# A change to a kernel

A Trainium2 kernel in raw Bass. Each change is traced through the code before it is run; then its result is given, and at the end why.

## The inputs

From the reference program:

~~~python
kernel_name = 'mk_perceiver_d2_seqx_r8_8c9abf'
~~~

The reference program's inputs, by name, type and shape:

~~~text
x: float32 [8, 32, 512]
ctx_4096: float32 [8, 512, 512]
L0_xattn_W_lin1: float32 [64, 256]
L0_xattn_b_lin1: float32 [64]
L0_xattn_W_lin2: float32 [64, 256]
L0_xattn_b_lin2: float32 [64]
L0_xattn_W_conv1: float32 [32, 64]
L0_xattn_W_conv2: float32 [64, 64]
L0_xattn_W_conv3: float32 [32, 128]
L0_attn_Wq: float32 [512, 4096]
L0_attn_bq: float32 [4096]
L0_attn_Wk: float32 [512, 4096]
L0_attn_bk: float32 [4096]
L0_attn_Wv: float32 [512, 4096]
L0_attn_bv: float32 [4096]
L0_attn_Wo: float32 [4096, 512]
L0_attn_bo: float32 [512]
L0_attn_gq: float32 [4096]
L0_attn_gk: float32 [4096]
L0_ffn_U1: float32 [512, 128]
L0_ffn_V1: float32 [128, 2752]
L0_ffn_U2: float32 [1376, 128]
L0_ffn_V2: float32 [128, 512]
L0_ffn_b1: float32 [2752]
L0_ffn_b2: float32 [512]
L1_xattn_Wq: float32 [512, 512]
L1_xattn_Wk: float32 [512, 128]
L1_xattn_Wv: float32 [512, 128]
L1_xattn_Wo: float32 [512, 512]
L1_attn_Lambda_ri: float32 [64, 2]
L1_attn_p_ri: float32 [64, 2]
L1_attn_q_ri: float32 [64, 2]
L1_attn_Vc_ri: float32 [64, 64, 2]
L1_attn_Ct_ri: float32 [1, 64, 2]
L1_attn_Bp: float32 [64, 1]
L1_attn_D: float32 [1]
L1_attn_log_step: float32 [1]
L1_ffn_w1: float32 [1792, 512]
L1_ffn_mean_w1: float32 [1792, 512]
L1_ffn_w2: float32 [512, 1792]
L1_ffn_mean_w2: float32 [512, 1792]
L1_ffn_w3: float32 [1792, 512]
L1_ffn_mean_w3: float32 [1792, 512]
~~~

## The kernel

This version passes the check below. Parts that the changes do not touch are left out, as marked.

~~~python
from contextlib import ExitStack
import numpy as np
import concourse.bass as bass
from concourse import mybir
F32 = mybir.dt.float32
F16 = mybir.dt.float16
BF16 = mybir.dt.bfloat16
I32 = mybir.dt.int32
ALU = mybir.AluOpType
ACT = mybir.ActivationFunctionType
AX = mybir.AxisListType
P = 128
B, C, N = 8, 32, 512
ROWS = B * C
RT = ROWS // P
KC = N // P
QB = P // C
METHODS = 4
WIN = 10
NUM_BITS = 10
CONSTANTS = ("ident", "identb", "iota", "headmask", "mask", "mask0", "times", "kvmask")
class Steps:
    def __init__(self, eng, sem, base=0):
        self.eng, self.sem, self.base, self.n = eng, sem, base, 0
    def __call__(self, ins):
        self.n += 1
        ins.then_inc(self.sem, 1)
        self.eng.wait_ge(self.sem, self.base + self.n)
# ... lines 29 to 38 left out
class Scope:
# ... lines 40 to 46 left out
    def sb(self, name, shape, dt=F32):
        return self.stack.enter_context(self.nc.sbuf_tensor(f"{self.name}_{name}", shape, dt))
    def ps(self, name, shape):
        bank = self.stack.enter_context(self.nc.psum_tensor(f"{self.name}_{name}", [P, N], F32))
        seen = bank[0:shape[0], 0:int(np.prod(shape[1:]))]
        if len(shape) == 3:
            return seen.rearrange("p (a b) -> p a b", b=shape[2])
        if len(shape) == 4:
            return seen.rearrange("p (a b c) -> p a b c", b=shape[2], c=shape[3])
        return seen
    def sem(self, name):
        handle = self.nc.alloc_semaphore(f"{self.name}_{name}")
        USED.append(handle)
        return handle
def phase_setup(nc, T, D):
    with Scope(nc, "setup") as s:
        loaded = s.sem("loaded")
        with nc.Block() as block:
            @block.sync
            def _(sp):
                sp.dma_start(T["x"][:], D["x"].rearrange("b c n -> (b c) n").rearrange("(t p) n -> p t n", p=P)).then_inc(loaded, 16)
                for name in CONSTANTS:
                    sp.dma_start(T[name][:], D[name]).then_inc(loaded, 16)
                sp.wait_ge(loaded, 16 * (1 + len(CONSTANTS)))
            @block.vector
            def _(dve):
                nc.vector.memset(T["ones"][:], 1.0)
def phase_layernorm(nc, T, name):
    with Scope(nc, name) as s:
# ... lines 76 to 82 left out
        step, var_ready, std_ready, xn_ready, turn_ready = (s.sem(n) for n in ("step", "var", "std", "xn", "turn"))
        with nc.Block() as block:
            @block.vector
            def _(dve):
# ... lines 87 to 90 left out
                nc.vector.tensor_scalar(var[:], mv[:, :, 1], 1e-5, None, ALU.add).then_inc(var_ready, 1)
# ... lines 92 to 94 left out
                for t in range(RT):
                    nc.vector.tensor_scalar(T["xn"][:, t, :], T["x"][:, t, :], mv[:, t, 0:1], rstd[:, t:t + 1],
                                            ALU.subtract, ALU.mult).then_inc(xn_ready, 1)
# ... lines 98 to 100 left out
            def _(act):
                act.wait_ge(var_ready, 1)
                nc.scalar.activation(std[:], var[:], ACT.Sqrt).then_inc(std_ready, 1)
                act.wait_ge(turn_ready, 2)
                nc.scalar.copy(T["xnT"][:, :, P:2 * P], turned[1][:].rearrange("p (c r) -> p c r", c=KC))
            @block.tensor
            def _(pe):
                for t in range(RT):
                    pe.wait_ge(xn_ready, t + 1)
                    for c in range(KC):
                        last = nc.tensor.transpose(turned[t][:, c * P:(c + 1) * P], T["xn"][:, t, c * P:(c + 1) * P], T["ident"][:])
                    last.then_inc(turn_ready, 1)
def phase_sort(nc, T, D):
    with Scope(nc, "sort") as s:
        rows = s.sb("rows", [C, N])
        low = s.sb("low", [C, 2])
        high = s.sb("high", [C, 2])
# ... lines 118 to 123 left out
        BT = B * KC
        S = s.sb("S", [P, 3, METHODS, BT], I32)
        S2 = s.sb("S2", [P, 3, METHODS, BT], I32)
        flip = s.sb("flip", [P, 2 * BT], I32)
        diff = s.sb("diff", [P, 2 * BT], I32)
        turn = s.sb("turn", [P, 2 * BT], I32)
        key = s.sb("key", [P, METHODS * BT], I32)
        keyHi = s.sb("keyHi", [P, METHODS * BT], I32)
# ... lines 132 to 139 stand in the diff
        tri = s.sb("tri", [P, P])
# ... lines 141 to 147 stand in the diff
            @block.sync
            def _(sp):
                for c in range(3):
                    sp.dma_start(rows[c * B:(c + 1) * B, :], D["ctx_4096"][:, c, :]).then_inc(loaded, 16)
                sp.dma_start(pts[:], D["pts"].rearrange("p (c t) -> p c t", t=KC)).then_inc(loaded, 16)
                sp.wait_ge(low_ready, 1)
                sp.dma_start(low_d.rearrange("(c k) -> c k", k=2), low[0:3 * B, :]).then_inc(low_out, 16)
                sp.wait_ge(low_out, 16)
                sp.dma_start(lowB[:], bass.AP(low_d.tensor, 0, [[0, P], [2, 3 * B], [1, 2]])).then_inc(low_in, 16)
# ... lines 157 to 160 left out
                for m in range(METHODS):
                    sp.dma_start(keysB[:, m * w:(m + 1) * w],
                                 bass.AP(keys_d.tensor, m * w, [[0, P], [1, w]])).then_inc(keys_in, 16)
            @block.gpsimd
            def _(pool):
                nc.gpsimd.memset(tri[:], 1.0).then_inc(lstep, 1)
                pool.wait_ge(lstep, 1)
                nc.gpsimd.affine_select(out=tri[:], in_=tri[:], compare_op=ALU.is_gt, fill=0.0, base=0,
                                        pattern=[[-1, P]], channel_multiplier=1).then_inc(tri_ready, 1)
            @block.tensor
            def _(pe):
                pe.wait_ge(key_ready, 1)
                nc.tensor.transpose(keyP[:], key[:].bitcast(F32), T["ident"][:]).then_inc(turned, 1)
            @block.vector
            def _(dve):
# ... lines 176 to 184 left out
                vec.tensor_scalar(low[R, 1:2], high[R, 1:2], float(2 ** NUM_BITS - 1), None, ALU.mult).then_inc(low_ready, 1)
# ... lines 186 to 235 left out
                                         op0=ALU.logical_shift_left, op1=ALU.bitwise_or).then_inc(key_ready, 1)
                dve.wait_ge(turned, 1)
                vec.tensor_copy(keyT[:], keyP[:]).then_inc(keyT_ready, 1)
                go(vec.memset(below[:], 0.0))
# ... lines 240 to 257 stand in the diff
SPAN = BLK + WIN - 1
PAD = WIN // 2
BLOCKS = -(-N // BLK)
NP = BLOCKS * BLK
# ... lines 262 to 268 stand in the diff
        turn_ready = s.sem("turn")
        with nc.Block() as block:
            @block.tensor
            def _(pe):
                for t in range(RT):
                    for c in range(KC):
                        last = nc.tensor.transpose(turned[t][:, c * P:(c + 1) * P], T[src][:, t, c * P:(c + 1) * P], T["ident"][:])
                    last.then_inc(turn_ready, 1)
            @block.vector
            def _(dve):
                dve.wait_ge(turn_ready, 1)
                nc.vector.tensor_copy(T[dst][:, :, 0:P], turned[0][:].rearrange("p (c r) -> p c r", c=KC))
            @block.scalar
            def _(act):
                act.wait_ge(turn_ready, 2)
                nc.scalar.copy(T[dst][:, :, P:2 * P], turned[1][:].rearrange("p (c r) -> p c r", c=KC))
def phase_order(nc, T, D, src, srcT, W, name):
    with Scope(nc, name) as s:
# ... lines 287 to 293 stand in the diff
            s.sem(n) for n in ("piece", "place", "used", "out", "step"))
        feat_out, feat_in, pad_step = s.sem("featout"), s.sem("featin"), s.sem("pad")
        ext, F4 = W["ext"], W["F4"]
        MT = METHODS * KC
        with nc.Block() as block:
            @block.sync
            def _(sp):
                sp.dma_start(feat_d.rearrange("(t p n) -> p t n", p=P, n=N), T[src][:]).then_inc(feat_out, 16)
                sp.wait_ge(feat_out, 16)
                for m in range(METHODS):
                    sp.dma_start(F4[m * C:(m + 1) * C, :, 0:N], feat_d.rearrange("(b c n) -> c b n", c=C, n=N)).then_inc(feat_in, 16)
                sp.wait_ge(feat_in, 16 * METHODS)
            @block.gpsimd
            def _(pool):
                nc.gpsimd.memset(F4[:, :, N:NP], 0.0)
                nc.gpsimd.memset(ext[:, :, 0:PAD], 0.0)
                pool.wait_ge(order_out, B + 2)
                nc.gpsimd.tensor_copy(ext[:, :, PAD + N:EXT], ext[:, :, PAD + N - 1:PAD + N].to_broadcast([P, B, EXT - PAD - N]))
            @block.vector
            def _(dve):
                vec = nc.vector
                with dve.Fori(0, B // 2) as pair:
                    go = Steps(dve, step, pair * 8)
                    for u in range(2):
# ... lines 318 to 324 left out
                        for m in range(METHODS):
                            for t in range(KC):
                                i = m * KC + t
                                dve.wait_ge(place_used, pair * (2 * MT) + (u * MT + i + 1))
                                vec.tensor_scalar(place[i % RING][:], W["iota"][:],
                                                  T["rank"][:, bass.ds((b * KC) + (m * B * KC + t), 1)], None,
                                                  ALU.is_equal).then_inc(place_ready, 1)
            @block.tensor
            def _(pe):
                pe.sem_inc(place_used, RING)
# ... lines 335 to 348 left out
            def _(act):
                act.sem_inc(order_out, 2)
                with act.Fori(0, B // 2) as pair:
                    for u in range(2):
                        act.wait_ge(place_used, pair * (2 * MT) + (RING + (u + 1) * MT))
                        nc.scalar.copy(ext[:, bass.ds(pair * 2 + u, 1), PAD:PAD + N],
                                       ordered[u][:].unsqueeze(1)).then_inc(order_out, 1)
def phase_window_weights(nc, T, D, W, which, O, name):
    perm = PERM[which]
    G = O // C
    PER = P // O
    NG = B // PER
    ext, F4 = W["ext"], W["F4"]
    with Scope(nc, name) as s:
# ... lines 363 to 375 left out
        loaded, made, split, done, copied, own_made, own_copied, step = (
            s.sem(n) for n in ("loaded", "made", "split", "done", "copied", "ownmade", "owncopied", "step"))
        rounded = s.sem("rounded")
        with nc.Block() as block:
            @block.sync
            def _(sp):
                sp.dma_start(lin[:], D[f"lin{which}"]).then_inc(loaded, 16)
                for r in range(PER):
                    sp.dma_start(convT[:, r * O:(r + 1) * O], D[f"convT{which}"]).then_inc(loaded, 16)
                sp.dma_start(bl[:], D[f"blin{which}"].rearrange("(p o) -> p o", o=1)).then_inc(loaded, 16)
            @block.tensor
            def _(pe):
# ... lines 388 to 394 left out
                pe.wait_ge(split, 1)
                i = 0
                for g in range(NG):
                    for h in range(HEADS):
                        if i >= 2:
                            pe.wait_ge(copied, i - 1)
                        for r in range(PER):
                            rows = slice(r * O, (r + 1) * O)
# ... lines 403 to 408 left out
                for g in range(NG):
                    if g >= 2:
                        pe.wait_ge(own_copied, g - 1)
                    for r in range(PER):
                        rows = slice(r * O, (r + 1) * O)
# ... lines 414 to 418 left out
            def _(dve):
# ... lines 420 to 428 left out
                    go(vec.tensor_scalar(wd[:, h, :], wp[:, O:2 * O], T["headmask"][:, h:h + 1], None, ALU.mult))
                vec.memset(W["own"][:, :, N:NP], 0.0).then_inc(split, 1)
                for g in range(NG):
                    dve.wait_ge(own_made, g + 1)
                    vec.tensor_scalar(W["own"][:, g, 0:N], cp[g % 2][:], bias[:], None, ALU.add).then_inc(own_copied, 1)
            @block.scalar
            def _(act):
                i = 0
                for g in range(NG):
                    for h in range(HEADS):
                        act.wait_ge(done, i + 1)
                        nc.scalar.copy(W["VT"][:, g, h, 0:N], vp[i % 2][:])
                        nc.scalar.copy(W["VT"][:, g, h, N:EXT], vq[i % 2][:]).then_inc(copied, 1)
                        i += 1
def phase_window_attention(nc, T, D, W, O, name):
    G = O // C
    PER = P // O
    NG = B // PER
    M = BLK * WIN
    K = HEADS * SPAN
# ... lines 449 to 456 stand in the diff
        prob = [s.sb(f"prob{u}", [M, QB, HEADS, SPAN]) for u in range(2)]
        pnorm = [s.sb(f"pnorm{u}", [M, QB, HEADS, SPAN]) for u in range(2)]
        top = [s.sb(f"top{u}", [M, HC]) for u in range(2)]
        total = [s.sb(f"total{u}", [M, HC]) for u in range(2)]
        inv = [s.sb(f"inv{u}", [M, HC]) for u in range(2)]
        probT = [s.sb(f"probT{u}", [K, QB * M]) for u in range(2)]
        vwin = [s.sb(f"vwin{u}", [P, G, HEADS, SPAN]) for u in range(2)]
        vT = [s.sb(f"vT{u}", [K, G * P]) for u in range(2)]
        H = s.sb("H", [P, G, NP * WIN])
        halves = {part: s.sb(part, [P, QB, HEADS, EXT], F16) for part in ("hi", "lo")}
# ... lines 467 to 477 left out
        (diff_ready, score_ready, sub_done, exp_done, inv_done, norm_done, win_ready, turned, copied, out_ready, added,
         top_done, sum_done, pstep, var_ready, std_ready, mult_done) = (
            s.sem(n) for n in ("diff", "score", "sub", "exp", "inv", "norm", "win", "turned", "copied", "outr", "added",
                               "top", "sum", "pstep", "var", "std", "mult"))
        def ticks(eng, body, before=None):
            for q in range(B // QB):
# ... lines 484 to 487 left out
                pairs = (BLOCKS - FIRST) // 2
                with eng.Fori(0, pairs) as j:
                    for u in range(2):
                        body(q, j * 2 + (FIRST + u), (FIRST + u) % 2)
                for t in range(FIRST + 2 * pairs, TICKS):
# ... lines 493 to 507 stand in the diff
                    f = F4[:, q * QB:(q + 1) * QB, bass.ds(k * BLK, BLK)]
                    ins = nc.gpsimd.tensor_tensor(diff[u][:], spread, f.unsqueeze(3).to_broadcast([P, QB, BLK, WIN]),
                                                  ALU.subtract)
                    if isinstance(t, int) and t == 0:
                        go = Steps(pool, pstep, q * 2 * PAD)
                        for n in range(PAD):
                            go(ins)
                            w = n + PAD
                            e0 = ext[:, q * QB:(q + 1) * QB, PAD:PAD + w]
                            last = ext[:, q * QB:(q + 1) * QB, PAD + w:PAD + w + 1]
                            own = F4[:, q * QB:(q + 1) * QB, n:n + 1]
                            go(nc.gpsimd.tensor_tensor(diff[u][:, :, n, 0:w], e0, own.to_broadcast([P, QB, w]), ALU.subtract))
                            ins = nc.gpsimd.tensor_tensor(diff[u][:, :, n, w:WIN], last.to_broadcast([P, QB, WIN - w]),
# ... lines 521 to 529 stand in the diff
                                            inv[u][:].unsqueeze(2).to_broadcast([M, HC, SPAN]), ALU.mult
                                            ).then_inc(norm_done, 1)
# ... lines 532 to 549 stand in the diff
                        for part, last in (("hi", False), ("lo", True)):
                            mm = nc.tensor.matmul(scoreP[u][:, r], diff[u][:, r].rearrange("p n i -> p (n i)"),
                                                  halves[part][:, r, :, bass.ds(k * BLK, SPAN)],
# ... lines 553 to 562 stand in the diff
                                            pe_ident[0:M, 0:M])
                    for g in range(G):
                        mm = nc.tensor.transpose(vP[u][:, g * P:(g + 1) * P], vwin[u][:, g].rearrange("p h w -> p (h w)"),
# ... lines 566 to 574 stand in the diff
                        mm = nc.tensor.matmul(outP[u][at:at + O, g, :], vT[u][:, g * P + at:g * P + at + O],
# ... lines 576 to 621 stand in the diff
            @block.vector
# ... lines 623 to 642 stand in the diff
                    go = Steps(dve, sum_done, q * BLOCKS + k)
# ... lines 644 to 661 stand in the diff
                            for c in range(WIN):
                                vec.bn_stats(stats[:, q * G + g, c, :], H[:, g, c * N:(c + 1) * N])
                            vec.tensor_reduce(best[:, q * G + g, :], H[:, g, 0:N * WIN].rearrange("p (n i) -> p n i", i=WIN),
# ... lines 665 to 675 stand in the diff
                for g in range(NG):
                    go(vec.bn_aggr(mv[:, g, :], stats[:, g].rearrange("p c k -> p (c k)")))
                vec.tensor_scalar(var[:], mv[:, :, 1], 1e-5, None, ALU.add).then_inc(var_ready, 1)
                dve.wait_ge(std_ready, 1)
# ... lines 680 to 685 left out
def phase_conv3(nc, T, D, f1, f2):
    with Scope(nc, "conv3") as s:
# ... lines 688 to 696 left out
        cleared, loaded, made, var_ready, std_ready, step = (s.sem(n) for n in ("clear", "loaded", "made", "var", "std", "step"))
        wt = D["conv3T"]
        with nc.Block() as block:
            @block.vector
            def _(dve):
# ... lines 702 to 710 left out
                vec.tensor_scalar(var[:], mv[:, :, 1], 1e-5, None, ALU.add).then_inc(var_ready, 1)
# ... lines 712 to 720 left out
            def _(act):
                act.wait_ge(var_ready, 1)
                nc.scalar.activation(std[:], var[:], ACT.Sqrt).then_inc(std_ready, 1)
            @block.sync
            def _(sp):
                sp.wait_ge(cleared, 3)
                for r in range(QB):
                    d = slice(r * C, (r + 1) * C)
                    sp.dma_start(w0[d, d], wt[0:C, :]).then_inc(loaded, 16)
                    sp.dma_start(w1[d, d], wt[C:2 * C, :]).then_inc(loaded, 16)
                    h = (r % 2) * 64
                    sp.dma_start(w2[h:h + 64, r // 2, d], wt[2 * C:4 * C, :]).then_inc(loaded, 16)
            @block.tensor
            def _(pe):
                pe.wait_ge(loaded, 16 * 3 * QB)
                for t in range(RT):
                    nc.tensor.matmul(acc[t][:], w0[:], T["xn"][:, t, :], start=True, stop=False)
                    nc.tensor.matmul(acc[t][:], w1[:], f1[:, t, :], start=False, stop=False)
                    nc.tensor.matmul(acc[t][:], w2[:, 0, :], f2[:, 2 * t, :], start=False, stop=False)
                    nc.tensor.matmul(acc[t][:], w2[:, 1, :], f2[:, 2 * t + 1, :], start=False, stop=True).then_inc(made, 1)
QH, HD = 32, 128
INNER = QH * HD
def phase_self_attention(nc, T, D):
    with Scope(nc, "attn") as s:
        wq, wk, wv = ([s.sb(f"w{n}{u}", [P, KC, HD]) for u in range(2)] for n in "qkv")
        qT, kT = (s.sb(n, [P, QH, ROWS]) for n in ("qT", "kT"))
        v = s.sb("v", [P, RT, INNER])
        bq, bk, bv, gq, gk = (s.sb(n, [P, QH]) for n in ("bq", "bk", "bv", "gq", "gk"))
# ... lines 749 to 755 stand in the diff
        with Scope(nc, "proj") as ph:
            qP, kP = ([ph.ps(f"{n}p{u}", [P, ROWS]) for u in range(2)] for n in "qk")
            vP = [ph.ps(f"vp{u}", [P, RT, HD]) for u in range(2)]
            with nc.Block() as block:
# ... lines 760 to 774 left out
                def _(pe):
# ... lines 776 to 788 left out
                                                      start=(c == 0), stop=(c == KC - 1))
                        mm.then_inc(v_made, 1)
                    for u in range(2):
                        head(u, u, 0, True)
# ... lines 793 to 798 stand in the diff
                    def head(h, u, first):
                        act.wait_ge(qk_made, h * 2 + 2)
                        if not first:
                            act.wait_ge(summed, h - 1)
                        for i, (src, bias) in enumerate(((qP, bq), (kP, bk))):
# ... lines 804 to 806 left out
                        nc.scalar.copy(v[:, :, bass.ds(h * HD, HD)], vP[u][:]).then_inc(v_used, 1)
# ... lines 808 to 813 left out
                def _(dve):
# ... lines 815 to 818 left out
                    def head(h, u):
                        dve.wait_ge(qk_made, h * 2 + 2)
                        dve.wait_ge(squared, h * 2 + 2)
                        for src, dst, bias, gain in ((qP, qT, bq, gq), (kP, kT, bk, gk)):
                            vec.tensor_scalar(dst[:, bass.ds(h, 1), :], src[u][:].unsqueeze(1), bias[:, bass.ds(h, 1)],
                                              gain[:, bass.ds(h, 1)], ALU.add, ALU.mult).then_inc(qk_used, 1)
                        vec.tensor_tensor(squares[:], squares[:], sq[u][:], ALU.add).then_inc(summed, 1)
# ... lines 826 to 829 left out
        HH = QH // 2
        with Scope(nc, "att2") as ph:
# ... lines 832 to 840 left out
            rms_made, rms_ready, root_ready, score_made, centred, exp_done, step, turned = (
                ph.sem(n) for n in ("rmsm", "rmsr", "root", "score", "centred", "exp", "step", "turned"))
            with nc.Block() as block:
                @block.tensor
                def _(pe):
                    for t in range(RT):
                        rows = slice(t * P, (t + 1) * P)
# ... lines 848 to 861 left out
                def _(dve):
# ... lines 863 to 865 left out
                    vec.tensor_scalar(rms[:], rmsP[:], 1.0 / INNER, 1e-6, ALU.mult, ALU.add).then_inc(rms_ready, 1)
# ... lines 867 to 870 left out
                    for i in range(4):
# ... lines 872 to 877 left out
                        vec.tensor_tensor(a, a, top[:, i * HH:(i + 1) * HH].unsqueeze(2).to_broadcast([P, HH, C]), ALU.subtract
                                          ).then_inc(centred, 1)
                    for i in range(4):
                        a, r = att[:, i * HH:(i + 1) * HH, :], slice(i * HH, (i + 1) * HH)
                        dve.wait_ge(exp_done, i + 1)
# ... lines 883 to 889 stand in the diff
                    nc.scalar.activation(std[:], rms[:], ACT.Sqrt).then_inc(root_ready, 1)
                    for i in range(4):
                        act.wait_ge(centred, i + 1)
# ... lines 893 to 899 stand in the diff
            bo = po.sb("bo", [P, N])
            wo_in = [po.sem(f"woin{u}") for u in range(4)]
            mixed, taken, wo_used, bo_in, ostep = (po.sem(n) for n in ("mixed", "taken", "woused", "boin", "ostep"))
            with nc.Block() as block:
                @block.sync
                def _(sp):
                    sp.dma_start(bo[:], bass.AP(D["bo"].tensor, 0, [[0, P], [1, N]])).then_inc(bo_in, 16)
                    for u in range(4):
                        sp.dma_start(wo[u][:], D["Wo"][u * P:(u + 1) * P, :]).then_inc(wo_in[u], 16)
                    with sp.Fori(0, QH // 4 - 1) as j:
                        for u in range(4):
                            sp.wait_ge(wo_used, j * 4 + (u + 1))
# ... lines 912 to 929 stand in the diff
                            mm = nc.tensor.matmul(outP[t][:], oT[:, h, t * P:(t + 1) * P], wo[h % 4][:],
                                                  start=(h == 0), stop=(h == QH - 1))
                        mm.then_inc(wo_used, 1)
# ... lines 933 to 944 stand in the diff
                    dve.wait_ge(wo_used, QH)
                    for t in range(RT):
                        go(vec.tensor_tensor(T["x"][:, t, :], outP[t][:], T["x"][:, t, :], ALU.add))
FF, RANK = 1376, 128
FCH = -(-FF // P)
def phase_lowrank_ffn(nc, T, D):
    with Scope(nc, "ffn0") as s:
# ... lines 952 to 965 left out
        loaded, p_made, p_taken, g_made, g_act, hid_ready, z_used, z_made, z_taken, o_made, step = (
            s.sem(n) for n in ("loaded", "pm", "pt", "gm", "ga", "hid", "zu", "zm", "zt", "om", "step"))
        size = [min(P, FF - j * P) for j in range(FCH)]
        with nc.Block() as block:
            @block.sync
            def _(sp):
                tail = size[-1]
                for dst, src in ((u1[:], D["U1"].rearrange("(c p) n -> p c n", p=P)), (v1[:], D["V1"]),
                                 (u2[:, 0:FCH - 1, :], D["U2"][0:(FCH - 1) * P, :].rearrange("(c p) n -> p c n", p=P)),
                                 (u2[0:tail, FCH - 1, :], D["U2"][(FCH - 1) * P:FF, :]), (v2[:], D["V2"]),
                                 (b1[:], D["b1"]), (b2[:], bass.AP(D["b2"].tensor, 0, [[0, P], [1, N]]))):
                    sp.dma_start(dst, src).then_inc(loaded, 16)
# ... lines 978 to 1001 left out
            def _(act):
                act.wait_ge(loaded, 16 * 7)
                for j in range(FCH):
                    act.wait_ge(g_made, j + 1)
                    if j >= 2:
                        act.wait_ge(hid_ready, j - 1)
                    nc.scalar.activation(act_g[j % 2][0:size[j], :], gP[j % 2][0:size[j], 0, :], ACT.Silu,
                                         bias=b1[0:size[j], 0, j:j + 1]).then_inc(g_act, 1)
            @block.vector
            def _(dve):
# ... lines 1012 to 1014 left out
                for j in range(FCH):
# ... lines 1016 to 1018 left out
                    vec.scalar_tensor_tensor(out=hid[j % 2][0:size[j], :], in0=gP[j % 2][0:size[j], 1, :],
                                             scalar=b1[0:size[j], 1, j:j + 1], in1=act_g[j % 2][0:size[j], :],
                                             op0=ALU.add, op1=ALU.mult).then_inc(hid_ready, 1)
# ... lines 1022 to 1028 left out
KVH, XD = 8, 16
REP = 4
def phase_cross_attention(nc, T, D):
    SCH = N // P
    with Scope(nc, "cross") as s:
# ... lines 1034 to 1052 left out
        mixP = s.ps("mix", [P, 2, KVH, XD])
# ... lines 1054 to 1058 left out
        with nc.Block() as block:
# ... lines 1060 to 1073 left out
            def _(pe):
# ... lines 1075 to 1094 left out
                def scores(b, u, g, first):
# ... lines 1096 to 1102 left out
                def turn(b, g, first):
                    pe.wait_ge(exp_done, b * KVH + (g + 1))
                    if not (first and g < 2):
                        pe.wait_ge(turn_taken, b * KVH + (g - 1))
                    for sc in range(SCH):
                        mm = nc.tensor.transpose(turnP[g % 2][:, sc * P:(sc + 1) * P], prob[g % 2][:, sc * P:(sc + 1) * P], T["ident"][:])
                    mm.then_inc(turned, 1)
                def mix(b, u, g, first):
# ... lines 1111 to 1140 left out
            def _(act):
                def batch(b, u, first):
# ... lines 1143 to 1146 left out
                    for g in range(KVH):
# ... lines 1148 to 1150 left out
                        nc.scalar.activation(prob[g % 2][:], scoreP[g % 2][:], ACT.Exp, bias=negtop[u][:, g:g + 1],
                                             accum_out=total[u][:, g:g + 1]).then_inc(exp_done, 1)
# ... lines 1153 to 1205 left out
def phase_state_space(nc, T, D):
    with Scope(nc, "s4") as s:
# ... lines 1208 to 1222 left out
        dr, di, mag, tmp, R = (s.sb(n, [P, N]) for n in ("dr", "di", "mag", "tmp", "R"))
# ... lines 1224 to 1234 left out
        with nc.Block() as block:
# ... lines 1236 to 1248 left out
            def _(act):
                act.wait_ge(loaded, 16 * 9)
                nc.scalar.activation(stepv[:], lstep[:], ACT.Exp).then_inc(step_ready, 1)
# ... lines 1252 to 1275 left out
            def _(dve):
                vec = nc.vector
                go = Steps(dve, go_s)
                mul, add, sub = ALU.mult, ALU.add, ALU.subtract
# ... lines 1280 to 1353 left out
def phase_binary_ffn(nc, T, D):
    WN = KC * FI
    with Scope(nc, "ffn1") as s:
        W = [s.sb(f"W{i}", [P, WN]) for i in range(3)]
        raw = [s.sb(f"raw{u}", [P, WN]) for u in range(2)]
        part = s.sb("part", [P, 3])
# ... lines 1360 to 1368 left out
        junk = s.sb("junk", [P, WN], BF16)
        with nc.Block() as block:
            @block.sync
            def _(sp):
                for i in range(3):
                    sp.dma_start(W[i][:], D[f"fmean{i}"]).then_inc(w_in[i], 16)
                    if i >= 2:
                        sp.wait_ge(w_ready, i - 1)
                    sp.dma_start(raw[i % 2][:], D[f"fw{i}"]).then_inc(w_in[i], 16)
            @block.gpsimd
            def _(pool):
                for i in range(3):
                    pool.wait_ge(w_in[i], 32)
                    nc.gpsimd.tensor_tensor(raw[i % 2][:], raw[i % 2][:], W[i][:], ALU.subtract).then_inc(subbed, 1)
# ... lines 1383 to 1443 left out
def phase_points(nc, T, D):
    with Scope(nc, "points") as s:
# ... lines 1446 to 1449 left out
        with Scope(nc, "win") as w:
            W = {"ext": w.sb("ext", [P, B, EXT]), "F4": w.sb("F4", [P, B, NP]), "iota": T["iota"]}
# ... lines 1452 to 1459 left out
                    W["own"] = v.sb("own", [P, NG, NP])
# ... lines 1461 to 1468 left out
        T = {
            "x": s.sb("x", [P, RT, N]),
            "xn": s.sb("xn", [P, RT, N]),
            "xnT": s.sb("xnT", [P, KC, ROWS]),
            "ident": s.sb("ident", [P, P]),
            "identb": s.sb("identb", [P, P], BF16),
            "ones": s.sb("ones", [P, P]),
            "iota": s.sb("iota", [P, N], F16),
            "headmask": s.sb("headmask", [P, HEADS]),
# ... lines 1478 to 1500 left out
                def _(sp):
                    sp.dma_start(D["out"].rearrange("b c n -> (b c) n").rearrange("(t p) n -> p t n", p=P), T["x"][:]).then_inc(stored, 16)
                    sp.wait_ge(stored, 16)
# ... lines 1504 to 1588 left out
~~~

## The check

Each version is built for the chip and then run in the instruction-level simulator with its race detector on. The run must end, and the outputs must be finite and agree with the reference within bounds. A version can fail by a data race, a semaphore race, a deadlock, NaN or inf, wrong values, a read of memory that it has not written, or a refusal by the build. The simulator fills memory that was never written with NaN and refuses most reads of bytes that still belong to an earlier tile.

## Change 1, to the kernel above

~~~diff
--- before.py
+++ after.py
@@ -132,8 +132,7 @@
         keyLo = s.sb("keyLo", [P, METHODS * BT], I32)
         keyT = s.sb("keyT", [P, P])
         keysB = s.sb("keysB", [P, METHODS * B * N])
-        junk = s.sb("junk", [P, N], BF16)
-        junk2 = s.sb("junk2", [P, P], BF16)
+        junk = [s.sb(f"junk{u}", [P, N], BF16) for u in range(3)]
         above = s.sb("above", [P, METHODS * B, KC])
         below = s.sb("below", [P, METHODS * B, KC])
         ties = s.sb("ties", [P, METHODS * B, KC])
@@ -141,7 +140,7 @@
         keyP = s.ps("keyP", [P, P])
         (step, loaded, low_ready, low_out, low_in, key_ready, keyT_ready, turned, keys_out, keys_in, lstep, tri_ready) = (
             s.sem(n) for n in ("step", "loaded", "low", "lowout", "lowin", "key", "keyT", "turned", "keysout", "keysin", "lstep", "tri"))
-        lstep2 = s.sem("counted")
+        counted = s.sem("counted")
         low_d = D["scratch_low"]
         keys_d = D["scratch_keys"]
         with nc.Block() as block:
@@ -240,18 +239,29 @@
                 dve.wait_ge(tri_ready, 1)
                 dve.wait_ge(keys_in, 16 * METHODS)
                 keyF = key[:].bitcast(F32)
+                PER_ROW = 3 * KC - 1
+                for u in range(3):
+                    vec.memset(junk[u][:], 0.0).then_inc(counted, 1)
                 with dve.Fori(0, METHODS * B) as mb:
-                    turn_of = Steps(dve, lstep2, mb * (3 * KC - 1))
+                    n = 0
                     for t in range(KC):
                         own = keyF[:, bass.ds(mb * KC + t, 1)]
-                        turn_of(vec.tensor_scalar(junk[:, 0:N - t * P], keysB[:, bass.ds(mb * N + t * P, N - t * P)], own,
-                                                  None, ALU.is_lt, ALU.add, accum_out=above[:, bass.ds(mb, 1), t]))
+                        dve.wait_ge(counted, mb * PER_ROW + n + 1)
+                        vec.tensor_scalar(junk[n % 3][:, 0:N - t * P], keysB[:, bass.ds(mb * N + t * P, N - t * P)], own,
+                                          None, ALU.is_lt, ALU.add, accum_out=above[:, bass.ds(mb, 1), t]).then_inc(counted, 1)
+                        n += 1
                         if t:
-                            turn_of(vec.tensor_scalar(junk[:, 0:t * P], keysB[:, bass.ds(mb * N, t * P)], own, None,
-                                                      ALU.is_le, ALU.add, accum_out=below[:, bass.ds(mb, 1), t]))
-                        turn_of(vec.scalar_tensor_tensor(out=junk2[:], in0=keysB[:, bass.ds(mb * N + t * P, P)],
-                                                         scalar=own, in1=tri[:], op0=ALU.is_equal, op1=ALU.mult,
-                                                         accum_out=ties[:, bass.ds(mb, 1), t]))
+                            dve.wait_ge(counted, mb * PER_ROW + n + 1)
+                            vec.tensor_scalar(junk[n % 3][:, 0:t * P], keysB[:, bass.ds(mb * N, t * P)], own,
+                                              None, ALU.is_le, ALU.add, accum_out=below[:, bass.ds(mb, 1), t]
+                                              ).then_inc(counted, 1)
+                            n += 1
+                        dve.wait_ge(counted, mb * PER_ROW + n + 1)
+                        vec.scalar_tensor_tensor(out=junk[n % 3][:, 0:P], in0=keysB[:, bass.ds(mb * N + t * P, P)],
+                                                 scalar=own, in1=tri[:], op0=ALU.is_equal, op1=ALU.mult,
+                                                 accum_out=ties[:, bass.ds(mb, 1), t]).then_inc(counted, 1)
+                        n += 1
+                dve.wait_ge(counted, METHODS * B * PER_ROW + 3)
                 go(vec.tensor_tensor(above[:], above[:], below[:], ALU.add))
                 go(vec.tensor_tensor(T["rank"][:].rearrange("p (a t) -> p a t", t=KC), above[:], ties[:], ALU.add))
 BLK = 12
@@ -262,7 +272,7 @@
 EXT = 528
 HEADS = 4
 PERM = ((2, 0, 3, 1), (1, 3, 0, 2))
-LAST_LAG = 3
+SCORE_LAG, SUM_LAG, TURN_LAG, OUT_LAG = 1, 2, 3, 4
 def phase_turn(nc, T, src, dst, name):
     with Scope(nc, name) as s:
         turned = [s.ps(f"turned{t}", [P, KC * P]) for t in range(RT)]
@@ -287,7 +297,7 @@
         feat_d = D[f"scratch_{name}"]
         piece = [s.sb(f"piece{u}", [P, 3, KC, C], BF16) for u in range(2)]
         rest = [s.sb(f"rest{u}", [P, KC, C]) for u in range(2)]
-        RING = 4
+        RING = 8
         place = [s.sb(f"place{u}", [P, N], BF16) for u in range(RING)]
         ordered = [s.ps(f"ordered{u}", [P, N]) for u in range(2)]
         piece_ready, place_ready, place_used, order_out, step = (
@@ -449,8 +459,8 @@
     S = QB * K
     HC = QB * HEADS
     ext, F4 = W["ext"], W["F4"]
-    TICKS = BLOCKS + LAST_LAG
-    FIRST = LAST_LAG + 2
+    TICKS = BLOCKS + OUT_LAG
+    FIRST = OUT_LAG + 3
     INV = 1.0 / float(np.sqrt(np.float32(32)))
     with Scope(nc, name) as s:
         diff = [s.sb(f"diff{u}", [P, QB, BLK, WIN], F16) for u in range(2)]
@@ -493,15 +503,20 @@
                     body(q, t, t % 2)
         def runs(t, lag):
             return not isinstance(t, int) or 0 <= t - lag < BLOCKS
+        def later(q, t, lag):
+            return not isinstance(t, int) or q * BLOCKS + t - lag >= 2
         def block_of(t, lag):
             return t - lag if isinstance(t, int) else t + (-lag)
-        high_ready, low_ready, fin = s.sem("high"), s.sem("low"), s.sem("fin")
+        both = H[:, 0, 0:QB * EXT].bitcast(F16)
+        whole = {part: both[:, i * QB * EXT:(i + 1) * QB * EXT].rearrange("p (b e) -> p b e", e=EXT)
+                 for i, part in enumerate(("hi", "lo"))}
+        high_ready, low_ready, split_done, fin = s.sem("high"), s.sem("low"), s.sem("split"), s.sem("fin")
         with nc.Block() as block:
             @block.gpsimd
             def _(pool):
                 def windows_minus_centre(q, t, u):
                     k = block_of(t, 0)
-                    if not isinstance(t, int) or q * BLOCKS + t >= 2:
+                    if later(q, t, 0):
                         pool.wait_ge(score_ready, q * BLOCKS - 1 + k)
                     e = ext[:, q * QB:(q + 1) * QB, bass.ds(k * BLK, BLK)]
                     spread = bass.AP(e.tensor, e.offset, [list(x) for x in e.ap] + [[1, WIN]])
@@ -521,9 +536,9 @@
                                                           own.to_broadcast([P, QB, WIN - w]), ALU.subtract)
                     ins.then_inc(diff_ready, 1)
                 def normalise(q, t, u):
-                    k = block_of(t, 1)
+                    k = block_of(t, SUM_LAG)
                     pool.wait_ge(inv_done, q * BLOCKS + 1 + k)
-                    if not isinstance(t, int) or q * BLOCKS + t - 1 >= 2:
+                    if later(q, t, SUM_LAG):
                         pool.wait_ge(turned, q * BLOCKS - 1 + k)
                     nc.gpsimd.tensor_tensor(pnorm[u][:].rearrange("p b h w -> p (b h) w"),
                                             prob[u][:].rearrange("p b h w -> p (b h) w"),
@@ -532,18 +547,18 @@
                 def tick(q, t, u):
                     if runs(t, 0):
                         windows_minus_centre(q, t, u)
-                    if runs(t, 1):
-                        normalise(q, t, 1 - u)
+                    if runs(t, SUM_LAG):
+                        normalise(q, t, (u - SUM_LAG) % 2)
                 ticks(pool, tick)
             @block.tensor
             def _(pe):
                 pe_ident = T["ident"]
                 def scores(q, t, u):
-                    k = block_of(t, 0)
+                    k = block_of(t, SCORE_LAG)
                     pe.wait_ge(diff_ready, q * BLOCKS + 1 + k)
-                    if not isinstance(t, int) or q * BLOCKS + t >= 2:
+                    if later(q, t, SCORE_LAG):
                         pe.wait_ge(sub_done, q * BLOCKS - 1 + k)
-                    first = isinstance(t, int) and t == 0
+                    first = isinstance(t, int) and t == SCORE_LAG
                     nc.tensor.matmul(scoreP[u][:], T["identb"][0:M, 0:M], T["mask0" if first else "mask"][:],
                                      start=True, stop=False, skip_group_check=True)
                     for r in range(QB):
@@ -553,10 +568,10 @@
                                                   start=False, stop=last, skip_group_check=True)
                     mm.then_inc(score_ready, 1)
                 def turn(q, t, u):
-                    k = block_of(t, 2)
+                    k = block_of(t, TURN_LAG)
                     pe.wait_ge(norm_done, q * BLOCKS + 1 + k)
                     pe.wait_ge(win_ready, q * BLOCKS + 1 + k)
-                    if not isinstance(t, int) or q * BLOCKS + t - 2 >= 2:
+                    if later(q, t, TURN_LAG):
                         pe.wait_ge(copied, (q * BLOCKS - 1) * 2 + k * 2)
                     for r in range(QB):
                         nc.tensor.transpose(probP[u][:, r * M:(r + 1) * M], pnorm[u][:, r].rearrange("p h w -> p (h w)"),
@@ -566,9 +581,9 @@
                                                  pe_ident[:])
                     mm.then_inc(turned, 1)
                 def weigh(q, t, u):
-                    k = block_of(t, 3)
+                    k = block_of(t, OUT_LAG)
                     pe.wait_ge(copied, (q * BLOCKS + 1) * 2 + k * 2)
-                    if not isinstance(t, int) or q * BLOCKS + t - 3 >= 2:
+                    if later(q, t, OUT_LAG):
                         pe.wait_ge(added, q * BLOCKS - 1 + k)
                     for r in range(QB):
                         g, at = r // PER, (r % PER) * O
@@ -576,46 +591,44 @@
                                               probT[u][:, r * M:(r + 1) * M], start=True, stop=True)
                     mm.then_inc(out_ready, 1)
                 def tick(q, t, u):
-                    if runs(t, 0):
-                        scores(q, t, u)
-                    if runs(t, 2):
-                        turn(q, t, u)
-                    if runs(t, 3):
-                        weigh(q, t, 1 - u)
+                    if runs(t, SCORE_LAG):
+                        scores(q, t, (u - SCORE_LAG) % 2)
+                    if runs(t, TURN_LAG):
+                        turn(q, t, (u - TURN_LAG) % 2)
+                    if runs(t, OUT_LAG):
+                        weigh(q, t, (u - OUT_LAG) % 2)
                 def before(q):
-                    pe.wait_ge(low_ready, HEADS * (q + 1))
+                    pe.wait_ge(low_ready, q + 1)
                 ticks(pe, tick, before)
             @block.scalar
             def _(act):
                 def exponent(q, t, u):
-                    k = block_of(t, 0)
+                    k = block_of(t, SCORE_LAG)
                     act.wait_ge(sub_done, q * BLOCKS + 1 + k)
                     nc.scalar.activation(prob[u][:], prob[u][:], ACT.Exp, scale=INV).then_inc(exp_done, 1)
                 def take_window(q, t, u):
-                    k = block_of(t, 1)
-                    if not isinstance(t, int) or q * BLOCKS + t - 1 >= 2:
+                    k = block_of(t, SUM_LAG)
+                    if later(q, t, SUM_LAG):
                         act.wait_ge(turned, q * BLOCKS - 1 + k)
                     nc.scalar.copy(vwin[u][:], W["VT"][:, q * G:(q + 1) * G, :, bass.ds(k * BLK, SPAN)]).then_inc(win_ready, 1)
                 def bring(q, t, u):
-                    k = block_of(t, 2)
+                    k = block_of(t, TURN_LAG)
                     act.wait_ge(turned, q * BLOCKS + 1 + k)
-                    if not isinstance(t, int) or q * BLOCKS + t - 2 >= 2:
+                    if later(q, t, TURN_LAG):
                         act.wait_ge(out_ready, q * BLOCKS - 1 + k)
                     nc.scalar.copy(probT[u][:], probP[u][:]).then_inc(copied, 1)
                     nc.scalar.copy(vT[u][:], vP[u][:]).then_inc(copied, 1)
                 def tick(q, t, u):
-                    if runs(t, 1):
-                        take_window(q, t, 1 - u)
-                    if runs(t, 0):
-                        exponent(q, t, u)
-                    if runs(t, 2):
-                        bring(q, t, u)
+                    if runs(t, SUM_LAG):
+                        take_window(q, t, (u - SUM_LAG) % 2)
+                    if runs(t, SCORE_LAG):
+                        exponent(q, t, (u - SCORE_LAG) % 2)
+                    if runs(t, TURN_LAG):
+                        bring(q, t, (u - TURN_LAG) % 2)
                 def high_halves(q):
                     if q:
-                        act.wait_ge(score_ready, q * BLOCKS)
-                    for h in range(HEADS):
-                        nc.scalar.activation(halves["hi"][:, :, h, :], ext[:, q * QB:(q + 1) * QB, :], ACT.Copy,
-                                             scale=T["headmask"][:, h:h + 1]).then_inc(high_ready, 1)
+                        act.wait_ge(fin, q * G)
+                    nc.scalar.copy(whole["hi"], ext[:, q * QB:(q + 1) * QB, :]).then_inc(high_ready, 1)
                 ticks(act, tick, high_halves)
                 act.wait_ge(var_ready, 1)
                 nc.scalar.activation(std[:], var[:], ACT.Sqrt).then_inc(std_ready, 1)
@@ -623,20 +636,20 @@
             def _(dve):
                 vec = nc.vector
                 def shift(q, t, u):
-                    k = block_of(t, 0)
+                    k = block_of(t, SCORE_LAG)
                     dve.wait_ge(score_ready, q * BLOCKS + 1 + k)
                     go = Steps(dve, top_done, q * BLOCKS + k)
                     sc = scoreP[u][:].rearrange("p b h w -> p (b h) w")
                     go(vec.tensor_reduce(top[u][:], sc, AX.X, ALU.max))
-                    if not isinstance(t, int) or q * BLOCKS + t >= 2:
+                    if later(q, t, SCORE_LAG):
                         dve.wait_ge(norm_done, q * BLOCKS - 1 + k)
                     vec.tensor_tensor(prob[u][:].rearrange("p b h w -> p (b h) w"), sc,
                                       top[u][:].unsqueeze(2).to_broadcast([M, HC, SPAN]), ALU.subtract).then_inc(sub_done, 1)
                 def sums(q, t, u):
-                    k = block_of(t, 1)
+                    k = block_of(t, SUM_LAG)
                     dve.wait_ge(exp_done, q * BLOCKS + 1 + k)
                     pr = prob[u][:].rearrange("p b h w -> p (b h) w")
-                    if isinstance(t, int) and t == 1:
+                    if isinstance(t, int) and t == SUM_LAG:
                         vec.tensor_tensor(pr, pr, T["times"][0:M].unsqueeze(1).to_broadcast([M, HC, SPAN]), ALU.mult
                                           ).then_inc(mult_done, 1)
                         dve.wait_ge(mult_done, q + 1)
@@ -644,18 +657,18 @@
                     go(vec.tensor_reduce(total[u][:], pr, AX.X, ALU.add))
                     vec.reciprocal(inv[u][:], total[u][:]).then_inc(inv_done, 1)
                 def add_own(q, t, u):
-                    k = block_of(t, 3)
+                    k = block_of(t, OUT_LAG)
                     dve.wait_ge(out_ready, q * BLOCKS + 1 + k)
                     own = W["own"][:, q * G:(q + 1) * G, bass.ds(k * BLK, BLK)].unsqueeze(3).to_broadcast([P, G, BLK, WIN])
                     vec.tensor_tensor(H[:, :, bass.ds(k * M, M)].rearrange("p g (n i) -> p g n i", i=WIN),
                                       outP[u][:].rearrange("p g (n i) -> p g n i", i=WIN), own, ALU.add).then_inc(added, 1)
                 def tick(q, t, u):
-                    if runs(t, 0):
-                        shift(q, t, u)
-                    if runs(t, 1):
-                        sums(q, t, 1 - u)
-                    if runs(t, 3):
-                        add_own(q, t, 1 - u)
+                    if runs(t, SUM_LAG):
+                        sums(q, t, (u - SUM_LAG) % 2)
+                    if runs(t, SCORE_LAG):
+                        shift(q, t, (u - SCORE_LAG) % 2)
+                    if runs(t, OUT_LAG):
+                        add_own(q, t, (u - OUT_LAG) % 2)
                     if isinstance(t, int) and t == TICKS - 1:
                         dve.wait_ge(added, (q + 1) * BLOCKS)
                         for g in range(G):
@@ -665,11 +678,15 @@
                                               AX.X, ALU.max).then_inc(fin, 1)
                         dve.wait_ge(fin, (q + 1) * G)
                 def low_halves(q):
-                    for h in range(HEADS):
-                        dve.wait_ge(high_ready, q * HEADS + h + 1)
-                        vec.scalar_tensor_tensor(out=halves["lo"][:, :, h, :], in0=ext[:, q * QB:(q + 1) * QB, :],
-                                                 scalar=T["headmask"][:, h:h + 1], in1=halves["hi"][:, :, h, :],
-                                                 op0=ALU.mult, op1=ALU.subtract).then_inc(low_ready, 1)
+                    dve.wait_ge(high_ready, q + 1)
+                    vec.tensor_tensor(whole["lo"], ext[:, q * QB:(q + 1) * QB, :], whole["hi"], ALU.subtract
+                                      ).then_inc(split_done, 1)
+                    dve.wait_ge(split_done, q + 1)
+                    for part in ("hi", "lo"):
+                        for h in range(HEADS):
+                            ins = vec.tensor_scalar(halves[part][:, :, h, :], whole[part], T["headmask"][:, h:h + 1], None,
+                                                    ALU.mult)
+                    ins.then_inc(low_ready, 1)
                 ticks(dve, tick, low_halves)
                 tail = s.sem("tail")
                 go = Steps(dve, tail)
@@ -749,7 +766,7 @@
         sq = [s.sb(f"sq{u}", [P, 2, ROWS]) for u in range(2)]
         squares = s.sb("squares", [P, 2, ROWS])
         att = s.sb("att", [P, RT * QH, C])
-        attT = s.sb("attT", [P, RT * QH, C])
+        attT = s.sb("attT", [P, RT * QH, QB, C])
         w_in = [s.sem(f"win{u}") for u in range(2)]
         loaded, qk_made, v_made, qk_used, v_used, squared, summed, scaled, cleared = (
             s.sem(n) for n in ("loaded", "qk", "v", "qkused", "vused", "squared", "summed", "scaled", "clear"))
@@ -793,6 +810,9 @@
                     with pe.Fori(0, QH // 2 - 1) as j:
                         for u in range(2):
                             head(j * 2 + (u + 2), u, j + 1, False)
+                @block.gpsimd
+                def _(pool):
+                    nc.gpsimd.memset(attT[:], 0.0)
                 @block.scalar
                 def _(act):
                     act.wait_ge(loaded, 16 * 5)
@@ -883,7 +903,9 @@
                         go(vec.tensor_reduce(total[:, r], a, AX.X, ALU.add))
                         go(vec.reciprocal(invt[:, r], total[:, r]))
                         go(vec.tensor_tensor(a, a, invt[:, r].unsqueeze(2).to_broadcast([P, HH, C]), ALU.mult))
-                        go(vec.transpose(attT[:, r, :], a))
+                        for d in range(QB):
+                            dd = slice(d * C, (d + 1) * C)
+                            go(vec.transpose(attT[dd, r, d, :], att[dd, r, :]))
                 @block.scalar
                 def _(act):
                     act.wait_ge(rms_ready, 1)
@@ -893,7 +915,8 @@
                         a = att[:, i * HH:(i + 1) * HH, :]
                         nc.scalar.activation(a, a, ACT.Exp).then_inc(exp_done, 1)
         with Scope(nc, "att3") as po:
-            mixP = [po.ps(f"mix{r}", [P, HH, C]) for r in range(QB)]
+            HB = 4
+            mixP = [po.ps(f"mix{u}", [P, HB, P]) for u in range(2)]
             outP = [po.ps(f"o{t}", [P, N]) for t in range(RT)]
             oT = qT
             wo = [po.sb(f"wo{u}", [P, N]) for u in range(4)]
@@ -912,18 +935,15 @@
                             sp.dma_start(wo[u][:], D["Wo"][bass.ds(j * (4 * P) + (u + 4) * P, P), :]).then_inc(wo_in[u], 16)
                 @block.tensor
                 def _(pe):
-                    for i in range(4):
-                        t = i // 2
-                        if i:
-                            pe.wait_ge(taken, QB * i)
-                        for r in range(QB):
-                            rows = slice(r * C, (r + 1) * C)
-                            for h in range(HH):
-                                hh = (i % 2) * HH + h
-                                mm = nc.tensor.matmul(mixP[r][:, h, :], v[rows, t, hh * HD:(hh + 1) * HD],
-                                                      attT[rows, i * HH + h, :], start=True, stop=True)
-                            mm.then_inc(mixed, 1)
-                    pe.wait_ge(taken, QB * 4)
+                    for i in range(RT * QH // HB):
+                        t, h0 = i // (QH // HB), i % (QH // HB) * HB
+                        if i >= 2:
+                            pe.wait_ge(taken, i - 1)
+                        for h in range(h0, h0 + HB):
+                            mm = nc.tensor.matmul(mixP[i % 2][:, h - h0, :], v[:, t, h * HD:(h + 1) * HD],
+                                                  attT[:, t * QH + h].rearrange("p b q -> p (b q)"), start=True, stop=True)
+                        mm.then_inc(mixed, 1)
+                    pe.wait_ge(taken, RT * QH // HB)
                     for h in range(QH):
                         pe.wait_ge(wo_in[h % 4], 16 * (h // 4 + 1))
                         for t in range(RT):
@@ -933,12 +953,12 @@
                 @block.vector
                 def _(dve):
                     vec = nc.vector
-                    for i in range(4):
-                        t, hs = i // 2, slice((i % 2) * HH, (i % 2 + 1) * HH)
-                        for r in range(QB):
-                            dve.wait_ge(mixed, QB * i + r + 1)
-                            vec.tensor_tensor(oT[:, hs, t * P + r * C:t * P + (r + 1) * C], mixP[r][:],
-                                              bv[:, hs].unsqueeze(2).to_broadcast([P, HH, C]), ALU.add).then_inc(taken, 1)
+                    for i in range(RT * QH // HB):
+                        t, h0 = i // (QH // HB), i % (QH // HB) * HB
+                        hs = slice(h0, h0 + HB)
+                        dve.wait_ge(mixed, i + 1)
+                        vec.tensor_tensor(oT[:, hs, t * P:(t + 1) * P], mixP[i % 2][:],
+                                          bv[:, hs].unsqueeze(2).to_broadcast([P, HB, P]), ALU.add).then_inc(taken, 1)
                     go = Steps(dve, ostep)
                     dve.wait_ge(bo_in, 16)
                     go(vec.tensor_tensor(T["x"][:], T["x"][:], bo[:].unsqueeze(1).to_broadcast([P, RT, N]), ALU.add))
~~~

### Trace

1. Hunks in order.
   - Sort buffers: `junk`, `junk2` become a ring `junk[0..2]` of [P,512] BF16; `lstep2` becomes `counted`.
   - Sort loop: waits follow each op less closely; buffer index is `n % 3`, `PER_ROW = 3*KC-1`.
   - Constants: lags 1, 2, 3, 4 replace `LAST_LAG = 3`.
   - Order phase: `RING` 4 to 8.
   - Window attention: `TICKS`, `FIRST`, `later`, scratch `whole` over `H[:, 0]`, semaphore `split_done`; every stage re-lagged; DVE and ACT order inside a tick altered.
   - Halves: ACT writes one unmasked hi; DVE writes lo and eight masked copies; `low_ready` rises once per q.
   - Self attention: `attT` becomes [P,64,4,32], zeroed by GpSimd, with block-diagonal transposes; `mixP` becomes two banks of four heads, contraction over 128 rows.

2. Sort, counts. KC = 512/128 = 4. One row has 4 `above`, 3 `below` and 4 `ties` ops, 11 in all, which is `PER_ROW`. Call an op's global number g = 11*mb + n. Three memsets raise `counted` to 3, and each op adds 1. Op g executes `dve.wait_ge(counted, mb * PER_ROW + n + 1)`, that is g+1. Before it, 3+g increments have been issued. The wait therefore proves the memsets and ops 0..g-3, and leaves g-2 and g-1 possibly unfinished. The count is reachable on each trip, so nothing hangs. The final wait is 32*11+3 = 355, exactly all increments.

3. Sort, first trip. n=0 waits 1: memset of `junk[0]` done. n=1 waits 2, n=2 waits 3. n=3 waits 4: op 0, the last writer of `junk[0]`, done. Inside a row the reuse distance is 3 and the wait covers it exactly.

4. Does that distance survive the row boundary? `n = 0` is set at the top of the loop body, and 11 % 3 = 2. The end of row 0 is: n=8 (`above`, t=3) in `junk[2]`; n=9 (`below`, t=3) in `junk[0][:, 0:384]`; n=10 (`ties`) in `junk[1][:, 0:128]`. Row 1, n=0 is g=11, writing `junk[0][:, 0:512]`. It waits for 12, which proves three memsets and ops 0..8. Op 9, the previous writer of the same columns 0..383, is not proven complete. Row 1, n=1 is g=12, writing `junk[1][:, 0:128]`; it waits for 13, proving ops 0..9. Op 10 wrote those same 128 columns and is not covered. Row 1, n=2 uses `junk[2]`, last written by op 8, and waits for 14, which covers ops 0..10.

5. Is another line closing it? The loop body holds no other wait, and `go` is called only before and after the loop. The loop's own branch is a sequencer matter and carries no semaphore in the printed code. The removed `turn_of` waited for each op before the next one, so this overlap was formerly ordered. The Trainium skill's VectorE page says the DRAIN is a start-to-start gap and not a visibility fence. Its measured failures are reads after writes, and one intervening op removed those on the chip; here an op does intervene. The values in `junk` are never read, so ranks stay right. What remains is a pair of overlapping writes with no semaphore between them, at 31 of the 32 row boundaries, for the detector to see. The priming memsets and the three-deep ring exist only to order such writes.

6. Sort outputs. `above`, `below` and `ties` entries are distinct per op; `below` column 0 was zeroed under `go`. The wait for 355 orders them before the adds.

7. `RING = 8`: MT = 16. Priming gives 8; place i waits i+1, thus i-7 uses finished, which frees slot i%8. 16 is a multiple of 8, so this ring does keep its phase across trips. PE lines are left out.

8. Window lags. BLOCKS = 43, TICKS = 47, FIRST = 7, pairs = 18: the dynamic loop covers t = 7..42 and the tail 43..46. The parity `(u - LAG) % 2` equals the block's parity. At tick t, Pool needs score t-2 (PE tick t-1); DVE needs exp t-2 (ACT tick t-1) and norm t-3 (Pool tick t-1); PE's turn t-3 needs norm and window of tick t-1; its weigh t-4 needs ACT's copy of tick t-1. ACT's bring t-3 needs PE tick t. No cycle.

9. Does q=1 break parity, as 43 is odd? Block 42 and the new block 0 both use slot 0, while Pool's wait is only 42. Pool already waited `inv_done` 43 in its drain, hence score 43. PE has seen `norm_done` 43 and `copied` 86. ACT has seen `turned` 43. DVE has seen `out_ready` 43. `pnorm[0]` is freed through inv 44, which DVE issues after `out_ready` 43. Covered. For `inv[u]`, shift(k) waited for norm k-2 before sums(k).

10. `whole`: each half takes 4*528 = 2112 F16; both fit in 2112 fp32 words of H's 5160. For q=1 ACT waits `fin >= G`, posted after the reads of H. DVE waits `high_ready`, then `split_done`. `add_own` overwrites the scratch only after `out_ready`, downstream of `low_ready` from the last masked copy. PE's reads of the q=0 halves ended before DVE saw score 43. All 528 ext columns are written (517 plus the replicated tail plus the front pad).

11. Attention. `attT` grows from 8 KiB to 32 KiB. Printed tensors: weights 12, qT and kT 64, v 32, sq and squares 6, att 8, attT 32, about 155 KiB with the biases; the complete total cannot be formed. Off-diagonal blocks come from the GpSimd memset in an earlier block. The transpose handles 32 partitions and sixteen 32x32 blocks per call. Sixteen groups use two full banks; PE waits `taken >= i-1` for i >= 2, freeing bank i%2, and 16 before reading oT. Each column range is a single start/stop matmul, so cleared bits harm no open group.

12. Weighing. The only unclosed place is the sort ring: `n` restarts while 11 is not a multiple of 3, so ops 9 and 11, and 10 and 12, write the same bytes without an ordering wait. It is met on the first row boundary on every schedule. The doubt is whether the detector flags same-engine writes two instructions apart. The forecast is a data race on `junk[0]` in the sort phase.

Verdict before the run: it fails with a data race (chance of passing: 21 in 100).

### Result

The version failed with a data race.

~~~text
RaceCondition: Single-core race (core 0)
WRITE(sort_junk0) without proper synchronization with prior op WRITE(sort_junk0) which is DVE instruction #226, but this WRITE is only synchronized with DVE instructions through #225.
Prior Instruction I-683 : DVE TensorScalarPtr out=[dt.bfloat16@sort_junk0_set:[[512, 128], [1, 384]], dt.float32@sort_below_set:R[DVE_tmp_681][[128, 128], [4, 1]]] in=[dt.float32@sort_keysB_set:R[DVE_tmp_590][[16384, 128], [1, 384]], dt.float32@sort_key_set:R[DVE_tmp_676][[128, 128], [1, 1]]] op0=AluOpType.is_le reverse0=False op1=AluOpType.add reverse1=False apply_transpose=False is_tensor_scalar_addr=False is_scalar_tensor_tensor=False is_tensor_tensor_scan=False negate_second_output=False  update:S[sort_counted]++1
Current Instruction I-585 : DVE TensorScalarPtr out=[dt.bfloat16@sort_junk0_set:[[512, 128], [1, 512]], dt.float32@sort_above_set:R[DVE_tmp_583][[128, 128], [4, 1]]] in=[dt.float32@sort_keysB_set:R[DVE_tmp_590][[16384, 128], [1, 512]], dt.float32@sort_key_set:R[DVE_tmp_592][[128, 128], [1, 1]]] op0=AluOpType.is_lt reverse0=False op1=AluOpType.add reverse1=False apply_transpose=False is_tensor_scalar_addr=False is_scalar_tensor_tensor=False is_tensor_tensor_scan=False negate_second_output=False  update:S[sort_counted]++1
~~~

## Trying a fix

Step 4 found it: #226, synchronized only through #225, is op 9's `below` write of 384 `sort_junk0` columns; the current 512-column write is the next row's op 0. A wait for `mb * PER_ROW + 3` at each row's start covers ops 9 and 10 before reuse.

~~~diff
--- before.py
+++ after.py
@@ -245,4 +245,5 @@
                 with dve.Fori(0, METHODS * B) as mb:
                     n = 0
+                    dve.wait_ge(counted, mb * PER_ROW + 3)
                     for t in range(KC):
                         own = keyF[:, bass.ds(mb * KC + t, 1)]
~~~

Three memsets and 11 ops per row make the new count exactly what has been issued at each row's start, so it is reachable and covers every earlier junk write. Inside a row the three-deep ring still holds, and no buffer is added. The remaining risk is a fault in the later window or attention phases that this race hid, above all in the scratch over `H` or the strided transposes. Chance of passing: 82 in 100.

The patched version passed the check.

The run confirms that the added wait closes the race and that no later phase fails the check; it was not run on a chip. It cures the fault and keeps the three-deep ring inside a row. It gives up overlap across each row boundary: op 0 also waits for op 10, which wrote `junk[1]`. Moving that wait to just before n=1 would bring the reported race back, because op 0 would again be ordered only through op 8. By the count, op 0 needs `mb * PER_ROW + 2` and n=1 needs `mb * PER_ROW + 3`; that pair of waits would leave op 0 free of op 10, but it was not run.

## Why change 1 failed

The rule comes from the message: a DVE write over bytes of an earlier DVE write needs a wait or an explicit drain that proves that earlier write finished; issue order alone does not satisfy the detector. Before the change, `Steps` waited for each operation's own increment before the next was issued. The contents of `junk` are never read and the results go to separate `accum_out` columns. Chip behaviour was not run.

The trace in hindsight. The forecast before the first run was right, and step 4 decided it.
Step 1 is false in "every stage re-lagged" and in "DVE and ACT order inside a tick altered": `windows_minus_centre` keeps lag 0, and ACT still calls `take_window`, `exponent`, `bring` in that order; only the DVE order changed.
Step 5 is false in "31 of the 32 row boundaries": `METHODS * B` is 32 rows, so there are 31 boundaries in all.
Step 10 is false in "517 plus the replicated tail plus the front pad": 517 already includes the pad of 5. The sum is 5 + 512 + 11 = 528.
The result settles step 12's doubt whether the detector flags DVE writes two instructions apart. Step 7 left the tensor-engine lines of the order phase open. The second pair, operations 10 and 12 on `junk[1]`, was not reported by the run, but it has the same gap by the count; the patched version orders it too.

To carry over. When a per-operation wait is relaxed to a ring of scratch buffers whose index restarts on each trip of a loop, check that the operations per trip are a multiple of the ring size, or recount the wait against the last writer across the loop boundary.
